# A change to a kernel

A Trainium2 kernel in raw Bass. Each change is traced through the code before it is run; then its result is given, and at the end why.

## The inputs

From the reference program:

~~~python
kernel_name = 'mk_cond_resid_d4_seqx_r2_c32cd9'
~~~

The reference program's inputs, by name, type and shape:

~~~text
x: float32 [2, 2048, 512]
cond_512: float32 [2, 256]
itok_BxS_0_999: int32 [2, 2048]
itok_BxS_0_4: int32 [2, 2048]
cond_64: float32 [2, 64]
fside_Bx32_0: float32 [2, 32]
mask_BxS_ik0: int32 [2, 2048]
L0_cond_k_aff_w: float32 [512, 256]
L0_cond_k_aff_b: float32 [512]
L0_cond_k_w: float32 [512, 512]
L0_cond_k_b: float32 [512]
L0_cond_o_aff_w: float32 [512, 256]
L0_cond_o_aff_b: float32 [512]
L0_cond_o_w: float32 [512, 512]
L0_cond_o_b: float32 [512]
L1_cond_W_dec: float32 [256, 15390]
L1_cond_b_dec: float32 [15390]
L1_cond_V: float32 [30, 512]
L2_cond_weight: float32 [512, 512]
L2_cond_bias: float32 [512]
L2_cond_affine_w: float32 [512, 256]
L2_cond_affine_b: float32 [512]
L3_cond_pw_g: float32 [500, 512]
L3_cond_pw_b: float32 [500, 512]
L3_cond_cp_g: float32 [5, 512]
L3_cond_cp_b: float32 [5, 512]
L3_cond_tm_g: float32 [5, 512]
L3_cond_tm_b: float32 [5, 512]
L3_cond_ms_g: float32 [3, 512]
L3_cond_ms_b: float32 [3, 512]
L3_cond_mem_W1: float32 [256, 512]
L3_cond_mem_b1: float32 [512]
L3_cond_mem_W2: float32 [512, 512]
L3_cond_mem_b2: float32 [512]
L3_cond_mem_g: float32 [512]
L3_cond_mem_be: float32 [512]
L3_cond_noi_W1: float32 [64, 512]
L3_cond_noi_b1: float32 [512]
L3_cond_noi_W2: float32 [512, 512]
L3_cond_noi_b2: float32 [512]
L3_cond_noi_g: float32 [512]
L3_cond_noi_be: float32 [512]
L3_cond_res_W1: float32 [32, 512]
L3_cond_res_b1: float32 [512]
L3_cond_res_W2: float32 [512, 512]
L3_cond_res_b2: float32 [512]
L3_cond_res_g: float32 [512]
L3_cond_res_be: float32 [512]
L3_cond_int_W1: float32 [3072, 512]
L3_cond_int_b1: float32 [512]
L3_cond_int_W2: float32 [512, 512]
L3_cond_int_b2: float32 [512]
L3_cond_int_g: float32 [512]
L3_cond_int_be: float32 [512]
L3_cond_aw: float32 [6]
~~~

## The kernel

This version passes the check below. Parts that the changes do not touch are left out, as marked.

~~~python
import numpy as np
import concourse.bass as bass
from concourse import mybir
from contextlib import ExitStack
F32 = mybir.dt.float32
F32R = mybir.dt.float32r
I32 = mybir.dt.int32
ALU = mybir.AluOpType
ACT = mybir.ActivationFunctionType
AX = mybir.AxisListType.X
B, N, F = 2, 2048, 512
P = 128
T = B * N // P
# ... lines 14 to 19 left out
S = 256
# ... lines 21 to 27 left out
LOW = 32
# ... lines 29 to 46 left out
SOFTMAX = ("mx", "low", "e", "total", "rinv", "a", "at")
# ... lines 48 to 75 left out
def order(engine):
    for s in range(-1, T + 1):
        yield "attend", s
    if engine == "ACT":
        yield "lift", 0
    yield "attend", T + 1
    yield "attend", T + 2
    if engine != "PE":
        yield "low_rank", 0
    yield "attend", T + 3
    yield "chunk", 0
    yield "attend", T + 4
    if engine == "SP":
        yield "refine", -2
    yield "split", "x"
    yield "chunk", 1
    yield "attend", T + 5
    yield "first_end", 2
    yield "split", "t"
    yield "chunk", 2
    yield "chunk", 3
    yield "attend", T + 6
    if engine == "POOL":
        yield "refine", -2
    if engine in ("ACT", "DVE"):
        yield "lift", 1
    yield "begin", 0
    yield "attend", T + 7
    yield "refine", -1
    if engine == "SP":
        yield "refine", 0
# ... lines 107 to 113 stand in the diff
    for kind, s in order(engine):
        if kind == "attend":
            attend(s, lambda o, s=s: 0 <= s - o < T)
            prepare(s)
        elif kind == "split":
            split(s)
        elif kind == "refine":
            refine(s, lambda o, s=s: 0 <= s - o < T)
        elif kind == "lift" and lift:
# ... lines 123 to 125 left out
        elif kind == "chunk" and chunk:
            chunk(0, s)
# ... lines 128 to 132 left out
def body(nc, sems, I, A, M, ident, cond, style_t, demod_t, wv, table_t, u_dram, a_dram, x1_dram, out):
# ... lines 134 to 143 left out
    x_in, xh, xl, kb, kt, k_diag, v, low_s, e, at, at_diag, om, oh, ol, xb = (
        A[n] for n in ("x_in", "xh", "xl", "kb", "kt", "k_diag", "v", "low", "e", "at", "at_diag", "om", "oh", "ol", "xb"))
    mx, total, rinv = A["mx"], A["total"], A["rinv"]
    cond_wide, u_row, u_got, u_t_room, v_rows, v_t, r_rows_room, a_buf, tab_part, fold = (
        A[n] for n in ("cond_wide", "u_row", "u_got", "u_t", "v_rows", "v_t", "r_rows", "a_buf", "tab_part", "fold"))
    u_t, r_rows = u_t_room[0:B * LOW, :], r_rows_room[0:B * LOW, :]
    aff, aff_bt, wsq, style2, stsq, vareps, minus_half, bias_t, last_w, last_b, last_u, last_m = (
        A[n] for n in ("aff2", "aff2_bt", "wsq2", "style2_t", "stsq2", "vareps2", "minus_half2", "bias2_t", "last_w", "last_b", "last_u", "last_m"))
    Wt, u_parts, v_parts, tab, tables = M["W"], M["u_parts"], M["v_parts"], M["tab"], M["tables"]
    scale2, bias2, bias1, codes, ids = (tables[n] for n in ("scale2", "bias2", "bias1", "codes", "ids"))
    half, xt, fh, fl, z, y, x3s, xn, h1, tt, ss, h, g_out, f2, o, path, comp, scal = (
        M[n] for n in ("half", "xt", "fh", "fl", "z", "y", "x3s", "xn", "h1", "tt", "ss", "h", "g_out", "f2", "o", "path", "comp", "scal"))
    out_raw, a_stage, b2, gain, shift, id_rows, one_hot, pid = (
        M[n] for n in ("out_raw", "a_stage", "b2", "gain", "shift", "id_rows", "one_hot", "pid"))
# ... lines 158 to 163 stand in the diff
    diag_k = (xb[2][:, :].rearrange("p (c q) -> p c q", c=C), v_rows[:, :].rearrange("p (c q) -> p c q", c=C))
    w_raw, w_sq = A["w_raw"], A["w_sq"]
    mlp_w1 = (raw[0][:, 0:2, :], raw[0][0:64, 2, :], raw[0][0:32, 3, :])
    mlp_w2 = raw[1:4]
    mlp_h1, mlp_h2, mlp_t = xb[0], xb[2], u_got[:, 0:C * MLP_ROWS].rearrange("p (c r) -> p c r", c=C)
    vec_b1, vec_b2, vec_g, vec_be = a_buf[0], a_buf[1], u_t_room, r_rows_room
    table_at = tab_part
    aff_kbt, stsq_ko, vareps_ko, half_ko = A["aff_kbt"], A["stsq_ko"], A["vareps_ko"], A["half_ko"]
# ... lines 172 to 178 left out
    with ExitStack() as ctx:
        _, ps, sem = allocator(nc, ctx, sems)
        with ExitStack() as early:
# ... lines 182 to 187 left out
            ps_o = ps0("ps_o", [P, F])
# ... lines 189 to 191 left out
        tp = [ps(f"tp{i}", [P, C, P]) for i in range(3)]
# ... lines 193 to 200 left out
        ps_h_t = ps_o[:, 0:C * MLP_ROWS].rearrange("p (c r) -> p c r", c=C)
        ps_rows_t = ps_o[:, 0:C * MLP_ROWS].rearrange("p (c r) -> p c r", c=C)
        ps_diag = (ps_o[:, :], ps_t[:, :, :].rearrange("p c q -> p (c q)"))
        ps_style_o = (ps_t[:, :, :].rearrange("p c q -> p (c q)"), ps_v[:, :, :, :].rearrange("p a h c -> p (a h c)"))
        x3_turned = tp[0][:, :, :].rearrange("p c q -> p (c q)")
        ps_style = ps_x[:, 0:C * B].rearrange("p (c b) -> p c b", c=C)
        ps_last = ps_x[0:B * LOW, C * B:C * B + B]
        ps_turned = ps_x[:, 0:C * B * LOW].rearrange("p (c k) -> p c k", c=C)
# ... lines 209 to 218 left out
        ones_ready = sem("ones_ready")
# ... lines 220 to 239 left out
        u_step = sem("u_step")
        r_step = sem("r_step")
        v_step = sem("v_step")
        demod2_step = sem("demod2_step")
# ... lines 244 to 280 left out
        bias_mm = sem("bias1_mm")
# ... lines 282 to 293 left out
        w_lo_ready = sem("w_lo_ready")
# ... lines 295 to 326 left out
        l3t_done = sem("l3t_done")
# ... lines 328 to 350 left out
        def _(sp):
# ... lines 352 to 472 left out
            def split(n):
                if n == "s":
                    for p in range(3):
                        count = len(range(p, T, 3))
                        if p == (T - 1) % 3:
                            sp.wait_ge(x1_ready, T)
                            sp.dma_start(x1_dram[GROUPS - 1, :, C - 1, :], xb[p][:, :]).then_inc(x1_stored[p], 16)
                    sp.wait_ge(o_done, T)
                    for tile, src in ((b2, "int_b2"), (gain, "int_g")):
                        sp.dma_start(tile[:, :], row(I[src], P)).then_inc(tables_in, 16)
# ... lines 483 to 489 left out
            def refine(s, has):
                g, k, ahead = front(s)
# ... lines 492 to 512 left out
            run_order("SP", attend, prepare, split, refine)
# ... lines 514 to 518 left out
            return mm
        def product_turned(out_ps, at_, w, x_hi, x_lo):
            terms = [(x, w_, c) for c in range(C) for x, w_ in ((x_hi, w[0]), (x_hi, w[1]), (x_lo, w[0]))]
            for n, (x, w_, c) in enumerate(terms):
                mm = nc.tensor.matmul(out_ps[:, :], w_[:, c, at_], x[:, c], start=n == 0, stop=n == len(terms) - 1)
            return mm
        def turn(src, bank):
            for c in range(C):
                mm = nc.tensor.transpose(bank[:, c, :], src[:, c * P:(c + 1) * P], ident[:, :])
# ... lines 528 to 533 stand in the diff
                for c in range(C):
                    mm = nc.tensor.matmul(ps_x[LOW * c:LOW * c + LOW, :], sq_wide[:, c, :], wsq_[:, c, :], start=True, stop=True)
                return mm
            def mix(s):
                t, p = s - 3, (s + 1) % 2
                pe.wait_ge(at_diag_ready, t + 1)
                pe.wait_ge(v_ready, t + 1)
                if later(t, 1):
                    pe.wait_ge(mix_step, nth(MIX, "back", t))
# ... lines 543 to 549 left out
            def project_o(s):
# ... lines 551 to 558 left out
                product_turned(ps_o, slice(fo * P, (fo + 1) * P), (wo_hi, wo_lo), oh[g % 2], ol[g % 2]).then_inc(o_done, 1)
# ... lines 560 to 563 left out
            def attend(s, has):
# ... lines 565 to 594 left out
                if has(1):
                    if later(s, 2):
                        pe.wait_ge(softmax_step, nth(SOFTMAX, "low", s - 1))
# ... lines 598 to 631 left out
            def fold_products(c):
# ... lines 633 to 637 left out
                for half in range(2):
                    cols = slice(half * F // 2, (half + 1) * F // 2)
                    for b, bank in enumerate((ps_x, ps_u)):
                        low = slice(b * LOW, (b + 1) * LOW)
                        mm = nc.tensor.matmul(bank[:, cols], u_t[low, c * P:(c + 1) * P], r_rows[low, cols], start=True, stop=True)
                        if half == 1:
                            mm.then_inc(a_mm, 1)
            def turn_rows(src, out_ps):
                for c in range(C):
                    mm = nc.tensor.transpose(out_ps[:, c, :], src[0:MLP_ROWS, c * P:(c + 1) * P], ident[0:MLP_ROWS, 0:MLP_ROWS])
# ... lines 648 to 656 stand in the diff
                if s == 0:
                    pe.wait_ge(diag_ready, 1)
                    nc.tensor.matmul(ps_diag[0], ones, diag_k[0], start=True, stop=True).then_inc(wide_mm, 1)
                    pe.wait_ge(mlp1_in, 16 * 5)
                    pe.wait_ge(cond_wide_ready, 1)
                    for c in range(S // P):
                        nc.tensor.matmul(ps_h[0:LOW, :], cond_wide[:, c, :], mlp_w1[0][:, c, :], start=c == 0, stop=c == S // P - 1)
                    nc.tensor.matmul(ps_h[LOW:2 * LOW, :], c64_wide[:, :], mlp_w1[1], start=True, stop=True)
                    nc.tensor.matmul(ps_h[2 * LOW:MLP_ROWS, :], c32_wide[:, :], mlp_w1[2], start=True, stop=True).then_inc(mlp_step, 1)
                    pe.wait_ge(diag_ready, 2)
                    nc.tensor.matmul(ps_diag[1], ones, diag_k[1], start=True, stop=True).then_inc(wide_mm, 1)
# ... lines 668 to 719 left out
                if s == 18:
                    pe.wait_ge(raw_in[3], 16)
                    pe.wait_ge(v_step, 3)
                    for c in range(C):
                        half = slice(B * LOW * (c % 2), B * LOW * (c % 2 + 1))
                        mm = nc.tensor.matmul(ps_x[half, :], v_t[:, c, :, :], raw[3][:, c, :], start=c < 2, stop=c >= 2)
# ... lines 726 to 733 left out
                if s == 23:
                    pe.wait_ge(raw_in[2], 16)
                    table_product(0, 2)
                    pe.wait_ge(u_step, 1)
                    pe.wait_ge(r_step, 3)
                    for c in range(C):
                        mm = nc.tensor.transpose(ps_turned[:, c, :], u_t[:, c * P:(c + 1) * P], ident[0:B * LOW, 0:B * LOW])
                    mm.then_inc(u_step, 1)
# ... lines 742 to 747 stand in the diff
                    row_sum(wsq).then_inc(demod2_step, 1)
# ... lines 749 to 754 stand in the diff
                        nc.tensor.matmul(ps_bias[:, 0, c, :], v_rows[0:LOW, c * P:(c + 1) * P], last_u[0:LOW, :], start=True, stop=True)
                    for c in range(C):
                        mm = nc.tensor.matmul(ps_bias[:, 1, c, :], r_rows[:, c * P:(c + 1) * P], last_m[:, :], start=True, stop=True)
                    mm.then_inc(bias_mm, 1)
                if FOLD_AT <= s < FOLD_AT + C:
                    fold_products(s - FOLD_AT)
                if s == 27:
                    pe.wait_ge(raw_in[1], 16 * 3)
# ... lines 763 to 768 left out
            def split(n):
                pass
            def chunk(g, fo):
                n = C * g + fo
                cols = slice(fo * P, (fo + 1) * P)
                if fo == 0:
                    pe.wait_ge(z_ready, g + 1)
                if later(n, 1):
                    pe.wait_ge(x2_ready, n)
                else:
                    pe.wait_ge(fold_step, 3)
                    pe.wait_ge(v_split, 2)
                nc.tensor.matmul(ps_v2[:, :], v_parts[:, cols], z[:, :], start=True, stop=True).then_inc(v_done, 1)
                if fo == 0 and g == SECOND:
                    pe.wait_ge(a_lo_ready, 2 * C)
                if later(n, 1):
                    pe.wait_ge(y_ready, n)
                else:
                    pe.wait_ge(k_step, nth(KEYS, "scaled", T))
                    pe.wait_ge(a_lo_ready, C)
                product_turned(ps_y, cols, Wt["2"], fh, fl).then_inc(l2_done, 1)
            def low_rank(g):
# ... lines 791 to 793 left out
                else:
                    pe.wait_ge(a_sum_ready, 2 * C - 1)
                    pe.wait_ge(u_step, 10)
                for n, x in enumerate((fh, fl)):
                    for j in range(C):
                        mm = nc.tensor.matmul(ps_z[:, :], u_parts[:, g // SECOND, j, :], x[:, j, :],
                                              start=n == 0 and j == 0, stop=n == 1 and j == C - 1)
                mm.then_inc(u_done, 1)
            def turn_x3(b):
# ... lines 803 to 806 left out
                else:
                    pe.wait_ge(softmax_step, nth(SOFTMAX, "low", T))
                for j in range(C):
                    mm = nc.tensor.transpose(tp[0][:, j, :], xt[q % 2][:, j, i * P:(i + 1) * P], ident[:, :])
                mm.then_inc(turned["x3"], 1)
            def x_product(c):
# ... lines 813 to 815 left out
                else:
                    pe.wait_ge(w_lo_ready, 1)
# ... lines 818 to 821 left out
            def refine(s, has):
                g, k, ahead = front(s)
                b, c, d = s + 1, s, s - 1
                if s == 0:
                    chunk(g, k - 1)
                if has(-1) and b > 0:
                    turn_x3(b)
                if has(0):
                    pe.wait_ge(t_ready, c + 1)
                    if later(c, 1):
                        pe.wait_ge(lo_ready["s"], c)
# ... lines 833 to 840 stand in the diff
                        pe.wait_ge(lo_ready["g"], d)
                    else:
                        pe.wait_ge(mix_step, nth(MIX, "back", T))
                    turn(g_out, tp[2]).then_inc(turned["g"], 1)
                if b == 0:
                    low_rank(g)
                    x_product(0)
                if has(0):
# ... lines 849 to 852 left out
                    turn(ss, tp[1]).then_inc(turned["s"], 1)
# ... lines 854 to 857 left out
                    turn(h, tp[0]).then_inc(turned["h"], 1)
                    if c == 0:
                        pe.wait_ge(w_lo_ready, 2)
                    product(ps_3, "t", Wt["t"], first=False, last=False).then_inc(l3t_done, 1)
                if ahead and k == 3:
                    chunk(g, 3)
                if has(1):
# ... lines 865 to 867 left out
                    else:
                        pe.wait_ge(w_lo_ready, 5)
                        pe.wait_ge(x1_ready, T)
                    product(ps_4, "g", Wt["out"]).then_inc(l4_done, 1)
                if has(0):
                    pe.wait_ge(lo_ready["s"], c + 1)
                    if c == 0:
                        pe.wait_ge(w_lo_ready, 3)
                    product(ps_3, "s", Wt["s"], first=False, last=False)
                if ahead and k == 0 and b > 0:
                    low_rank(g)
                if has(0):
                    pe.wait_ge(lo_ready["h"], c + 1)
                    if c == 0:
                        pe.wait_ge(w_lo_ready, 4)
# ... lines 883 to 887 left out
            run_order("PE", attend, prepare, split, refine, None, low_rank, chunk, begin)
        @block.scalar
        def _(act):
# ... lines 891 to 909 left out
            def attend(s, has):
# ... lines 911 to 918 left out
                if has(2):
                    t = s - 2
                    act.wait_ge(softmax_step, nth(SOFTMAX, "low", t + 1))
# ... lines 922 to 950 left out
            def prepare(s):
# ... lines 952 to 973 left out
                        if b == 0:
                            act.wait_ge(mlp_step, 2)
                            nc.scalar.activation(mlp_h1[0:MLP_ROWS, :], mlp_h1[0:MLP_ROWS, :], ACT.Silu).then_inc(mlp_step, 1)
                    act.wait_ge(aw_step, 2)
                    nc.scalar.activation(aw_exp[:, :], aw_low[:, :], ACT.Exp).then_inc(aw_step, 1)
                if 2 <= s < 2 + C:
                    act.wait_ge(wo_in, 16 * 2)
                    split_high(1, s - 2)
# ... lines 982 to 988 stand in the diff
                if s == 28:
                    act.wait_ge(u_step, 1)
                    act.wait_ge(tab_used, 6)
                    nc.scalar.activation(tab_part[:, :], ps_tab[:, :], ACT.Copy).then_inc(part_ready, 1)
            def split(n):
                w = Wt[n][0]
                if n == "x":
                    act.wait_ge(x_sum_ready, 3)
                    act.wait_ge(scores_done, T)
                    act.wait_ge(tab_used, 6)
                    nc.scalar.activation(w[:, :, :], raw[0][:, :, :], ACT.Copy).then_inc(w_hi_ready, 1)
                elif n == "t":
                    act.wait_ge(o_done, G * (GROUPS - 1))
                    act.wait_ge(raw_in[1], 16 * 3)
                    nc.scalar.activation(w[:, :, :], raw[1][:, :, :], ACT.Copy, scale=wv[:, 1:2]).then_inc(w_hi_ready, 1)
                elif n == "s":
                    act.wait_ge(o_done, T)
                    act.wait_ge(raw_in[2], 16 * 2)
                    nc.scalar.activation(w[:, :, :], raw[2][:, :, :], ACT.Copy, scale=wv[:, 5:6]).then_inc(w_hi_ready, 1)
                elif n == "h":
                    act.wait_ge(raw_in[3], 16 * 2)
                    act.wait_ge(w_lo_ready, 2)
# ... lines 1011 to 1017 stand in the diff
                if count > 0:
                    act.wait_ge(used, count)
                else:
                    act.wait_ge(o_done, T)
                nc.scalar.activation(hi[n][:, :, :], bank[:, :, :], ACT.Copy).then_inc(hi_ready[n], 1)
            def normalize(k, t, dst, src):
                act.wait_ge(norm_step[k], nth(NORM, "shift", t + 1) + (k == LN3 and t == T - 1))
                nc.scalar.activation(dst, src, ACT.Identity, bias=shift_n[:, k:k + 1], scale=rstd[:, k:k + 1]).then_inc(applied[k], 1)
# ... lines 1026 to 1028 left out
            def layer2_out(g, fo):
                n, b = C * g + fo, g // SECOND
                act.wait_ge(l2_done, n + 1)
                if later(n, 1):
                    act.wait_ge(x3_ready, n)
                else:
                    act.wait_ge(fold_step, 1)
                    act.wait_ge(const_ready, 4)
                nc.scalar.activation(y[:, :], ps_y[:, :], ACT.Identity, bias=bias2[:, fo, b:b + 1],
                                     scale=scale2[:, fo, b:b + 1]).then_inc(y_ready, 1)
# ... lines 1039 to 1048 left out
            def low_rank(g):
# ... lines 1050 to 1055 left out
                else:
                    act.wait_ge(v_split, 2)
                    act.wait_ge(bias_mm, 1)
                nc.scalar.activation(z[:, :], ps_z[:, :], ACT.Copy).then_inc(z_hi_ready, 1)
            def begin():
# ... lines 1061 to 1064 left out
                split("h")
                act.wait_ge(k_done, T)
                normalize(LN1, 0, xn[:, :], x3_turned)
            def refine(s, has):
                g, k, ahead = front(s)
                b, c, d, f = s + 1, s, s - 1, s - 2
                if b == 0:
                    low_rank(g)
                    split("s")
                if has(1):
                    act.wait_ge(l3_done, d + 1)
                    if later(d, 1):
                        act.wait_ge(turned["g"], d)
# ... lines 1078 to 1083 stand in the diff
                    normalize(LN3, f, f2[:, :], f2[:, :])
                if has(-1) and b > 0:
                    act.wait_ge(h1_ready, b)
# ... lines 1087 to 1093 stand in the diff
                if has(0):
                    high("s", c, tp[1], l3_done, c)
                if d == T - 1:
                    act.wait_ge(norm_step[LN3], nth(NORM, "var", T) + 1)
# ... lines 1098 to 1109 stand in the diff
                    act.wait_ge(l3x_done, b)
                    nc.scalar.activation(hi["x3"][:, :, :], xt[q % 2][:, :, i * P:(i + 1) * P], ACT.Copy).then_inc(hi_ready["x3"], 1)
                if ahead and k == 0 and b > 0:
                    low_rank(g)
            run_order("ACT", attend, prepare, split, refine, lift, low_rank, layer2_out, begin)
        @block.vector
        def _(dve):
# ... lines 1117 to 1123 stand in the diff
            dve.wait_ge(style_k_in, 16 * 3)
            nc.vector.tensor_copy(cond_wide[:, :, 0:B], cond[:, :, :]).then_inc(cond_wide_ready, 1)
            def style_of(j, sums, step):
                dve.wait_ge(style_step, step)
                nc.vector.tensor_tensor(style_t[:, j, :, :], sums, aff_kbt[:, j, :].unsqueeze(2).to_broadcast((P, C, B)),
                                        ALU.add).then_inc(style_step, 1)
                dve.wait_ge(style_step, step + 1)
                nc.vector.tensor_tensor(sq_wide[:, :, 0:B], style_t[:, j, :, :], style_t[:, j, :, :], ALU.mult).then_inc(style_step, 1)
            def split_low(j, c):
                dve.wait_ge(wsplit_hi[j], c + 1)
                nc.vector.tensor_tensor((wk_lo, wo_lo)[j][:, c, :], w_raw[j][:, c, :], (wk_hi, wo_hi)[j][:, c, :].bitcast(F32),
                                        ALU.subtract).then_inc(wsplit_lo[j], 1)
# ... lines 1136 to 1142 left out
            def low_o(t):
                g, j = divmod(t, G)
                dve.wait_ge(oh_ready, t + 1)
                nc.vector.tensor_tensor(ol[g % 2][:, :, j, :], ps_t[:, :, :], oh[g % 2][:, :, j, :].bitcast(F32), ALU.subtract).then_inc(ol_ready, 1)
            def x1_end(s):
                n = s - O_AT
                g, fo = divmod(n, G)
                b = g * G // TB
                dve.wait_ge(o_done, n + 1)
                dve.wait_ge(xb_ready, n + 1)
                if n == 0:
                    dve.wait_ge(demod_ready, 3)
# ... lines 1155 to 1162 stand in the diff
                    if later(t, 1):
                        dve.wait_ge(softmax_step, nth(SOFTMAX, "low", t))
                    nc.vector.reduce_max(mx[:, :], ps_s[:, :, :], axis=AX).then_inc(softmax_step, 1)
                    dve.wait_ge(softmax_step, nth(SOFTMAX, "mx", t + 1))
                    if later(t, 1):
                        dve.wait_ge(softmax_step, nth(SOFTMAX, "e", t))
                    nc.vector.tensor_tensor(low_s[:, :, :], ps_s[:, :, :], mx[:, :].unsqueeze(2).to_broadcast((P, PR, D)),
                                            ALU.subtract).then_inc(softmax_step, 1)
# ... lines 1171 to 1185 left out
                        dve.wait_ge(softmax_step, nth(SOFTMAX, "a", t))
                    nc.vector.reciprocal(rinv[:, :], total[:, :]).then_inc(softmax_step, 1)
                if s == T + 1:
                    x1_end(s)
                if has(0):
                    dve.wait_ge(k_done, s + 1)
                    if later(s, 1):
                        dve.wait_ge(k_step, nth(KEYS, "turned", s))
# ... lines 1194 to 1199 stand in the diff
                    if later(t, 1):
                        dve.wait_ge(at_diag_ready, t)
                    nc.vector.transpose(at[:, :, :], e[:, :, :]).then_inc(softmax_step, 1)
                if s == T + 1:
                    lift(0)
                if has(0):
                    dve.wait_ge(k_step, nth(KEYS, "biased", s + 1))
                    if later(s, 2):
# ... lines 1208 to 1212 left out
                if has(-1):
                    t = s + 1
                    dve.wait_ge(xh_ready, t + 1)
                    nc.vector.tensor_tensor(xl[:, :, :], x_in[t % 2][:, :, :], xh[:, :, :].bitcast(F32), ALU.subtract).then_inc(xl_ready, 1)
                if s == T + 2:
                    low_o(T - 1)
            def fold_low(c):
                dve.wait_ge(a_hi_ready, c + 1)
                nc.vector.tensor_tensor(Wt["2"][1][:, c, :], a_buf[0][:, :], Wt["2"][0][:, c, :].bitcast(F32),
                                        ALU.subtract).then_inc(a_lo_ready, 1)
            def fold_sum(b, c):
                dve.wait_ge(a_mm, 2 * c + b + 1)
                if later(c, 1):
                    if b == 0:
                        dve.wait_ge(a_lo_ready, c)
                    else:
# ... lines 1229 to 1234 stand in the diff
                    dve.wait_ge(aw_step, 6)
                for j, item in enumerate(((0, 1, 5), (2, 3, 4))[n]):
                    nc.vector.tensor_scalar(table_t[:, item, :, :], ps_rows_t[:, :, LOW * j:LOW * j + TABLE], wv[:, item:item + 1], None,
                                            ALU.mult).then_inc(table_ready, 1)
            def prepare(s):
                m = slice(0, MLP_ROWS)
                if s == -1:
                    dve.wait_ge(consts_in, 16 * 4)
# ... lines 1243 to 1249 left out
                if s == 0:
                    dve.wait_ge(ones_ready, 1)
                    for b in range(B):
                        nc.vector.tensor_scalar(select[:, b, :], ones, pick[:, B + b:B + b + 1], None, ALU.mult).then_inc(select_ready, 1)
# ... lines 1254 to 1258 left out
                    nc.vector.tensor_scalar(aw_low[:, :], aw[:, :], aw_max[:, 0:1], None, ALU.subtract).then_inc(aw_step, 1)
# ... lines 1260 to 1285 left out
                if s == 3:
                    table_rows_t(0)
                    dve.wait_ge(mlp_step, 11)
                    nc.vector.tensor_scalar(mlp_h2[m, :], mlp_h2[m, :], mlp_mv[m, 0:1], mlp_rstd[m, :], ALU.subtract, ALU.mult).then_inc(mlp_step, 1)
# ... lines 1290 to 1302 left out
                if s == 8:
# ... lines 1304 to 1306 left out
                    for b in range(B):
                        rows = slice(b * LOW, (b + 1) * LOW)
                        nc.vector.tensor_copy(last_m[rows, b:b + 1], last_u[rows, b:b + 1]).then_inc(style_ready, 1)
                    nc.vector.tensor_tensor(sq_wide[:, :, 0:B], style2[:, :, :], style2[:, :, :], ALU.mult).then_inc(style_ready, 1)
                if s == 10:
                    dve.wait_ge(v_step, 1)
                    for b in range(B):
                        nc.vector.tensor_tensor(v_t[:, :, b, :], ps_v_t, style2[:, :, b].unsqueeze(2).to_broadcast((P, C, LOW)),
                                                ALU.mult).then_inc(v_step, 1)
                if s == 11:
                    nc.vector.tensor_copy(v_parts[:, :], v_rows[:, :]).then_inc(v_split, 1)
                    dve.wait_ge(v_split, 1)
                    nc.vector.tensor_tensor(v_parts[64:96, :], v_rows[64:96, :], v_parts[64:96, :].bitcast(F32), ALU.subtract).then_inc(v_split, 1)
# ... lines 1320 to 1323 left out
                    dve.wait_ge(tab_used, 1)
                    nc.vector.tensor_scalar(flat(raw[0]), flat(raw[0]), wv[:, 2:3], None, ALU.mult).then_inc(x_sum_ready, 1)
                if s == 22:
                    dve.wait_ge(tab_used, 2)
                    dve.wait_ge(x_sum_ready, 1)
                    nc.vector.scalar_tensor_tensor(flat(raw[0]), flat(raw[1]), wv[:, 3:4], flat(raw[0]), ALU.mult, ALU.add).then_inc(x_sum_ready, 1)
                if s == 22:
                    dve.wait_ge(u_back, 16 * B)
# ... lines 1332 to 1355 stand in the diff
                    dve.wait_ge(const_ready, 3)
                    nc.vector.tensor_tensor(bias2[:, :, :], bias2[:, :, :], bias_t[:, :].unsqueeze(2).to_broadcast((P, C, B)),
                                            ALU.add).then_inc(const_ready, 1)
                if FOLD_AT <= s < FOLD_AT + C:
                    fold_sum(1, s - FOLD_AT)
                if FOLD_AT < s <= FOLD_AT + C:
                    fold_low(s - FOLD_AT - 1)
                if FOLD_AT <= s < FOLD_AT + C:
                    fold_sum(0, s - FOLD_AT)
                if s == FOLD_AT + C:
# ... lines 1366 to 1368 left out
                    nc.vector.tensor_tensor(tab[LOW:LOW + TABLE, :], ps_x[0:TABLE, :], tab[0:TABLE, :].bitcast(F32), ALU.subtract).then_inc(fold_step, 1)
            def split(n):
                dve.wait_ge(w_hi_ready, SPLITS.index(n) + 1)
                w_hi, w_lo = Wt[n]
                if n == "h":
                    dve.wait_ge(w_lo_ready, 2)
                if n == "out":
                    dve.wait_ge(w_lo_ready, 4)
                if n in block_of:
                    item = block_of[n]
                    nc.vector.scalar_tensor_tensor(flat(w_lo), flat(staged_raw[n]), wv[:, item:item + 1], flat(w_hi).bitcast(F32),
                                                   ALU.mult, ALU.subtract).then_inc(w_lo_ready, 1)
                else:
                    nc.vector.tensor_tensor(flat(w_lo), flat(staged_raw[n]), flat(w_hi).bitcast(F32), ALU.subtract).then_inc(w_lo_ready, 1)
            def low(n, t, bank):
                dve.wait_ge(hi_ready[n], t + 1)
                nc.vector.tensor_tensor(lo[n][:, :, :], bank[:, :, :], hi[n][:, :, :].bitcast(F32), ALU.subtract).then_inc(lo_ready[n], 1)
# ... lines 1386 to 1402 left out
            def layer1_end(g, fo):
                n, b = C * g + fo, g // SECOND
                dve.wait_ge(v_done, n + 1)
                if n == 0:
                    dve.wait_ge(const_ready, 4)
                nc.vector.scalar_tensor_tensor(xt[g % 2][:, fo, :], ps_v2[:, :], bias1[:, fo, b:b + 1], xt[g % 2][:, fo, :],
                                               ALU.add, ALU.add).then_inc(x2_ready, 1)
            def second_low(j):
                dve.wait_ge(a_hi_ready, C + j + 1)
                nc.vector.tensor_tensor(Wt["2"][1][:, j, :], a_stage[j % 2][:, :], Wt["2"][0][:, j, :].bitcast(F32),
                                        ALU.subtract).then_inc(a_lo_ready, 1)
# ... lines 1414 to 1420 left out
            def lift(g):
                dve.wait_ge(x1_hi_ready, g + 1)
                nc.vector.tensor_tensor(fl[:, :, :], xt[g % 2][:, :, :], fh[:, :, :].bitcast(F32), ALU.subtract).then_inc(x1_lo_ready, 1)
# ... lines 1424 to 1426 left out
            def low_rank(g):
# ... lines 1428 to 1431 left out
                nc.vector.tensor_tensor(z[32:64, :], ps_z[32:64, :], z[32:64, :].bitcast(F32), ALU.subtract).then_inc(z_ready, 1)
            def layer_ends(g, fo):
                if fo != 2:
                    layer1_end(g, fo)
                layer2_end(g, fo)
            def x3_low(b):
                q, i = divmod(b, G)
                dve.wait_ge(hi_ready["x3"], b + 1)
                nc.vector.tensor_tensor(lo["x3"][:, :, :], xt[q % 2][:, :, i * P:(i + 1) * P], hi["x3"][:, :, :].bitcast(F32),
                                        ALU.subtract).then_inc(lo_ready["x3"], 1)
            def first_norm(b):
                dve.wait_ge(turned["x3"], b + 1)
                moments(LN1, b, x3_turned)
                if b == 1:
                    low("t", 0, tp[1])
# ... lines 1447 to 1460 left out
            def refine(s, has):
                g, k, ahead = front(s)
                b, c, d, f = s + 1, s, s - 1, s - 2
                if has(2):
                    shifts(LN3, f)
                if f == T - 1:
                    dve.wait_ge(fn_ready, T)
                    dve.wait_ge(tables_in, 16 * 3)
                    nc.vector.tensor_tensor(f2[:, :], f2[:, :], gain[:, :], ALU.mult).then_inc(fg_ready, 1)
# ... lines 1470 to 1475 stand in the diff
                    split("s")
# ... lines 1477 to 1483 stand in the diff
                if has(0):
# ... lines 1485 to 1490 stand in the diff
                    dve.wait_ge(h1b_ready, b + 1)
                    moments(LN2, b, h1[:, :])
                if has(0):
                    dve.wait_ge(rows_in, 16 * (c + 1))
                    if later(c, 1):
                        dve.wait_ge(l3_done, c)
                    nc.vector.tensor_scalar(one_hot[:, :], id_rows[:, :], codes[:, 0:1], None, ALU.is_equal).then_inc(hot_ready, 1)
                if has(-1):
                    shifts(LN2, b)
                if ahead and k == 0 and g >= 2:
                    lift(g)
# ... lines 1502 to 1508 stand in the diff
                    if later(d, 1):
                        dve.wait_ge(o_ready, d)
                    else:
                        dve.wait_ge(tables_in, 16 * 3)
                    nc.vector.tensor_tensor(f2[:, :], ps_4[:, :], b2[:, :], ALU.add).then_inc(f2_ready, 1)
                    dve.wait_ge(f2_ready, d + 1)
                    moments(LN3, d, f2[:, :])
                if d == T - 1:
# ... lines 1517 to 1520 left out
                if ahead and k == 0 and b > 0:
                    low_rank(g)
            run_order("DVE", attend, prepare, split, refine, lift, low_rank, layer_ends, begin, layer1_end)
        @block.gpsimd
        def _(pool):
# ... lines 1526 to 1562 left out
            def prepare(s):
# ... lines 1564 to 1582 left out
                if s == 5:
                    pool.wait_ge(wide_mm, B)
                    nc.gpsimd.memset(v_rows[:, :], 0.0).then_inc(pads_zero, 1)
                    pool.wait_ge(rows_turned, 1)
                    nc.gpsimd.memset(tab_part[:, :], 0.0).then_inc(pads_zero, 1)
                if s == 9:
                    pool.wait_ge(mlp_step, 6)
                    nc.gpsimd.memset(u_got[:, :], 0.0).then_inc(pads_zero, 1)
                    nc.gpsimd.memset(tab[:, :].bitcast(F32), 0.0)
# ... lines 1592 to 1598 stand in the diff
                pass
            def power(k, t):
                pool.wait_ge(norm_step[k], nth(NORM, "var", t + 1))
                if later(t, 1):
                    pool.wait_ge(norm_step[k], nth(NORM, "shift", t))
                    pool.wait_ge(applied[k], t)
                nc.gpsimd.tensor_tensor(rstd[:, k:k + 1], var_eps[:, k:k + 1], half[:, :], ALU.pow).then_inc(norm_step[k], 1)
            def refine(s, has):
                b, d, f, ahead = s + 1, s - 1, s - 2, s + 2
# ... lines 1608 to 1642 left out
                if ahead == 1:
                    power(LN1, 1)
                if has(-2):
                    if later(ahead, 1):
                        pool.wait_ge(path_in, 16 * ahead)
                        pool.wait_ge(comp_in, 16 * ahead)
                        pool.wait_ge(scal_in, 16 * ahead)
                    else:
                        pool.wait_ge(small_in, 16 * 8)
                    nc.gpsimd.tensor_copy(pid[:, :], ids[:, :, ahead]).then_inc(pid_ready, 1)
                    pool.wait_ge(pid_ready, ahead + 1)
                    if later(ahead, 1):
                        pool.wait_ge(h1b_ready, ahead)
                        pool.wait_ge(s_ready, ahead)
                        pool.wait_ge(t_ready, ahead)
                        pool.wait_ge(h_ready, ahead)
# ... lines 1659 to 1666 left out
            run_order("POOL", attend, prepare, split, refine)
def program(nc, I, out):
# ... lines 1669 to 1671 left out
    with ExitStack() as ctx:
# ... lines 1673 to 1681 left out
        A, M = {}, {}
# ... lines 1683 to 1693 left out
        u_parts = sb("u_parts", [P, B, C, P], F32R)
# ... lines 1695 to 1702 left out
        Wt = {"2": [sb(f"w2_{part}", [P, C, F], F32R) for part in ("high", "low")]}
        with ExitStack() as first:
# ... lines 1705 to 1718 left out
            A["v_t"] = sb1("v_t", [P, C, B, LOW])
# ... lines 1720 to 1727 left out
            A["low"] = sb1("low", [P, PR, D])
# ... lines 1729 to 1742 left out
        for n in ("h", "out"):
            Wt[n] = [sb(f"w{n}_{part}", [P, C, F], F32R) for part in ("high", "low")]
# ... lines 1745 to 1766 left out
        Wt["x"] = [sb(f"wx_{part}", [P, C, F], F32R) for part in ("high", "low")]
# ... lines 1768 to 1775 left out
        for n in ("t", "s"):
            Wt[n] = [sb(f"w{n}_{part}", [P, C, F], F32R) for part in ("high", "low")]
# ... lines 1778 to 1781 left out
        M |= {"W": Wt, "u_parts": u_parts, "v_parts": v_parts, "tab": tab, "tables": tables}
        staged(nc, body, I, A, M, ident, cond, style_t, demod_t, wv, table_t, u_dram, a_dram, x1_dram, out)
def kernel(x, cond_512, itok_BxS_0_999, itok_BxS_0_4, cond_64, fside_Bx32_0, mask_BxS_ik0, **w):
# ... lines 1785 to 1793 left out
    for at in (0, LOW):
        for first, count, what in ((TABLE_BATCH, B, batch), (TABLE_COMP, 5, comps), (TABLE_SCALE, 3, scales)):
            id_rows[:, at + first:at + first + count, :] = what[:, None, :]
            codes[at + first:at + first + count, 0] = np.arange(count)
    table_rows = np.zeros((MLP_ROWS, F), np.float32)
    for at, block, name in ((TABLE_COMP, 0, "cp_b"), (TABLE_COMP, 1, "tm_b"), (TABLE_SCALE, 2, "ms_b")):
        rows = np.asarray(w[f"L3_cond_{name}"])
        table_rows[LOW * block + at:LOW * block + at + len(rows)] = rows
# ... lines 1802 to 1815 left out
    arrays = {
# ... lines 1817 to 1845 left out
        "mask_l": np.stack([np.ones(P, np.float32), sign]),
# ... lines 1847 to 1853 left out
    I = {k: nc.dram_tensor(f"in_{k}", a.shape, mybir.dt.from_np(a.dtype), kind="ExternalInput").ap() for k, a in arrays.items()}
# ... lines 1855 to 1858 left out
~~~

## The check

Each version is built for the chip and then run in the instruction-level simulator with its race detector on. The run must end, and the outputs must be finite and agree with the reference within bounds. A version can fail by a data race, a semaphore race, a deadlock, NaN or inf, wrong values, a read of memory that it has not written, or a refusal by the build. The simulator fills memory that was never written with NaN and refuses most reads of bytes that still belong to an earlier tile.

## Change 1, to the kernel above

~~~diff
--- before.py
+++ after.py
@@ -107,7 +107,6 @@
         yield "split", "s"
     else:
         yield "refine", 0
-    yield "split", "out"
     for s in range(1, T + 2):
         yield "refine", s
 def run_order(engine, attend, prepare, split, refine, lift=None, low_rank=None, chunk=None, begin=None, first_end=None):
@@ -158,6 +157,7 @@
     stats, mean_var, var_eps, inverse, rstd, shift_n = (M[n] for n in ("stats", "mean_var", "var_eps", "inverse", "rstd", "shift_n"))
     hi, lo = M["hi"], M["lo"]
     ones = v_t[:, :, :, :].rearrange("p c b k -> p (c b k)")[:, 0:P]
+    all_ones = v_t[:, :, :, :].rearrange("p c b k -> p (c b k)")
     pick, select, sq_wide, row_sums = A["pick"], A["select"], A["sq_wide"], u_row
     affs = (wsq[:, 0:2, :], wsq[:, 2:4, :])
     aff_ob = om
@@ -528,6 +528,11 @@
             return mm
         @block.tensor
         def _(pe):
+            def keep_busy(bank, count):
+                for i in range(count):
+                    nc.tensor.matmul(bank[:, 0:2 * P], ones, all_ones, start=True, stop=True)
+            pe.wait_ge(ones_ready, 1)
+            keep_busy(ps_o, 5)
             pe.wait_ge(style_k_in, 16 * 3)
             styles_turned(nc, ps_first, affs[0], cond).then_inc(style_step, 1)
             def row_sum(wsq_):
@@ -648,9 +653,11 @@
                 return mm
             def prepare(s):
                 if s == -1:
+                    keep_busy(ps_o, 4)
                     pe.wait_ge(style_step, 3)
                     pe.wait_ge(square_ready[0], C)
                     row_sum(w_sq[0]).then_inc(squares_step, 1)
+                    keep_busy(ps_o, 1)
                     pe.wait_ge(consts_in, 16 * 4)
                     pe.wait_ge(squares_step, 2)
                     column_sum().then_inc(squares_step, 1)
@@ -742,6 +749,7 @@
                 if s == 24:
                     pe.wait_ge(raw_in[1], 16 * 2)
                     table_product(4, 3)
+                if s == 25:
                     pe.wait_ge(u_step, 10)
                     pe.wait_ge(wsq_ready, 1)
                     pe.wait_ge(style_ready, 4)
@@ -749,6 +757,7 @@
                 if s == 26:
                     pe.wait_ge(raw_in[2], 16 * 2)
                     table_product(5, 4)
+                if s == 28:
                     pe.wait_ge(demod2_step, 2)
                     column_sum().then_inc(demod2_step, 1)
                     for c in range(C):
@@ -833,8 +842,8 @@
                     else:
                         pe.wait_ge(v_ready, T)
                     turn(tt, tp[1]).then_inc(turned["t"], 1)
-                if ahead and k >= 1 and s != 0:
-                    chunk(g, k - 1)
+                if ahead and k >= 1 and s != 1:
+                    chunk(g, k if s == 0 else k - 1)
                 if has(1):
                     pe.wait_ge(g_ready, d + 1)
                     if later(d, 1):
@@ -982,7 +991,7 @@
                 if s == 19:
                     act.wait_ge(r_step, 1)
                     nc.scalar.activation(r_rows[:, :], ps_x[0:B * LOW, :], ACT.Copy).then_inc(r_step, 1)
-                if s == 25:
+                if s == 26:
                     act.wait_ge(demod2_step, 1)
                     act.wait_ge(u_stored, 16 * RANK)
                     nc.scalar.activation(row_sums[:, :], ps_x[:, :], ACT.Copy).then_inc(demod2_step, 1)
@@ -1011,7 +1020,7 @@
                     nc.scalar.activation(w[:, :, :], raw[3][:, :, :], ACT.Copy, scale=wv[:, 0:1]).then_inc(w_hi_ready, 1)
                 else:
                     act.wait_ge(out_raw_in, 16)
-                    act.wait_ge(w_lo_ready, 4)
+                    act.wait_ge(w_lo_ready, 3)
                     nc.scalar.activation(w[:, :, :], out_raw[:, :, :], ACT.Copy).then_inc(w_hi_ready, 1)
             def high(n, t, bank, used, count):
                 act.wait_ge(turned[n], t + 1)
@@ -1078,6 +1087,8 @@
                     else:
                         act.wait_ge(w_lo_ready, 5)
                     nc.scalar.activation(g_out[:, :], ps_3[:, :], ACT.Silu).then_inc(g_ready, 1)
+                if s == 0:
+                    layer2_out(g, k - 1)
                 if has(0):
                     high("t", c, tp[1], l3_done, c)
                 if has(2):
@@ -1087,7 +1098,7 @@
                     act.wait_ge(t_ready, b)
                     act.wait_ge(s_ready, b)
                     normalize(LN1, b, xn[:, :], x3_turned)
-                if ahead and k >= 1:
+                if ahead and k >= 1 and s != 0:
                     layer2_out(g, k - 1)
                 if has(1):
                     high("g", d, tp[2], l4_done, d)
@@ -1098,12 +1109,15 @@
                     nc.scalar.activation(rstd[:, LN3:LN3 + 1], inverse[:, :], ACT.Sqrt).then_inc(norm_step[LN3], 1)
                 if ahead and k == 0 and g >= 2:
                     lift(g)
+                if c == 0:
+                    high("h", 0, tp[0], l3t_done, 1)
+                    split("out")
                 if has(-1):
                     act.wait_ge(h1b_ready, b + 1)
                     normalize(LN2, b, h1[:, :], h1[:, :])
                 if ahead and k == 3:
                     layer2_out(g, 3)
-                if has(0):
+                if has(0) and c > 0:
                     high("h", c, tp[0], l3t_done, c + 1)
                 if has(-1) and b > 0:
                     q, i = divmod(b, G)
@@ -1117,7 +1131,7 @@
             nc.vector.memset(half_ko[:, :, :, :], -0.5)
             nc.vector.memset(minus_half[:, :, :], -0.5)
             nc.vector.memset(half[:, :], -0.5)
-            nc.vector.memset(ones, 1.0).then_inc(ones_ready, 1)
+            nc.vector.memset(all_ones, 1.0).then_inc(ones_ready, 1)
             for d in k_diag:
                 nc.vector.memset(d[:, :, :, :], 0.0).then_inc(diag_zero, 1)
             dve.wait_ge(pads_zero, 1)
@@ -1155,8 +1169,6 @@
                 nc.vector.scalar_tensor_tensor(xb[n % 3][:, :], ps_o[:, :], demod_t[:, 1, fo, b:b + 1], xb[n % 3][:, :],
                                                ALU.mult, ALU.add).then_inc(x1_ready, 1)
             def attend(s, has):
-                if has(4) and s != T + 3:
-                    low_o(s - 4)
                 if has(2):
                     t = s - 2
                     dve.wait_ge(scores_done, t + 1)
@@ -1194,6 +1206,8 @@
                     if s % TB == 0:
                         dve.wait_ge(demod_bc_ready, s // TB + 1)
                     nc.vector.tensor_tensor(kb[:, :], ps_k[:, :], bc[:, DEMOD_K, s // TB, :], ALU.mult).then_inc(k_step, 1)
+                if has(4) and s != T + 3:
+                    low_o(s - 4)
                 if has(2):
                     t = s - 2
                     dve.wait_ge(softmax_step, nth(SOFTMAX, "a", t + 1))
@@ -1229,6 +1243,13 @@
                         dve.wait_ge(a_stored[(c - 1) % 2], 16 * ((c + 1) // 2))
                 nc.vector.scalar_tensor_tensor(a_buf[b][:, :], raw[3][:, c, :], style2[:, c, b:b + 1], (ps_x, ps_u)[b][:, :],
                                                ALU.mult, ALU.add).then_inc(a_sum_ready, 1)
+            def split_u(b):
+                rows = ps_turned[:, :, b * LOW:(b + 1) * LOW]
+                for k in range(3):
+                    nc.vector.tensor_copy(u_parts[:, b, :, k * LOW:(k + 1) * LOW], rows).then_inc(u_step, 1)
+                dve.wait_ge(u_step, 2 + 4 * b + 3)
+                nc.vector.tensor_tensor(u_parts[:, b, :, 3 * LOW:4 * LOW], rows, u_parts[:, b, :, 0:LOW].bitcast(F32),
+                                        ALU.subtract).then_inc(u_step, 1)
             def table_rows_t(n):
                 dve.wait_ge(rows_turned, n + 1)
                 if n == 0:
@@ -1332,24 +1353,20 @@
                     nc.vector.tensor_tensor(u_t[:, :], u_got[0:B * LOW, :], tab_part[0:B * LOW, :], ALU.add).then_inc(u_step, 1)
                 if s == 23:
                     dve.wait_ge(u_step, 2)
-                    for b in range(B):
-                        for k in range(3):
-                            nc.vector.tensor_copy(u_parts[:, b, :, k * LOW:(k + 1) * LOW], ps_turned[:, :, b * LOW:(b + 1) * LOW]).then_inc(u_step, 1)
-                    dve.wait_ge(u_step, 8)
-                    for b in range(B):
-                        nc.vector.tensor_tensor(u_parts[:, b, :, 3 * LOW:4 * LOW], ps_turned[:, :, b * LOW:(b + 1) * LOW],
-                                                u_parts[:, b, :, 0:LOW].bitcast(F32), ALU.subtract).then_inc(u_step, 1)
+                    split_u(0)
+                if s == 24:
+                    split_u(1)
                 if s == 25:
                     dve.wait_ge(tab_used, 4)
                     dve.wait_ge(x_sum_ready, 2)
                     nc.vector.scalar_tensor_tensor(flat(raw[0]), flat(raw[1]), wv[:, 4:5], flat(raw[0]), ALU.mult, ALU.add).then_inc(x_sum_ready, 1)
-                if s == 27:
+                if s == 28:
                     dve.wait_ge(demod2_step, 3)
                     nc.vector.tensor_scalar(vareps[:, :, :], ps_first, 1e-8, None, ALU.add).then_inc(demod2_step, 1)
                     dve.wait_ge(bias_mm, 1)
                     nc.vector.tensor_copy(bias1[:, :, :], ps_bias[:, 0, :, :]).then_inc(const_ready, 1)
                     nc.vector.tensor_copy(bias2[:, :, :], ps_bias[:, 1, :, :]).then_inc(const_ready, 1)
-                if s == 28:
+                if s == T + 2:
                     dve.wait_ge(demod2_step, 5)
                     dve.wait_ge(const_ready, 2)
                     nc.vector.tensor_tensor(bias2[:, :, :], bias2[:, :, :], scale2[:, :, :], ALU.mult).then_inc(const_ready, 1)
@@ -1470,6 +1487,8 @@
                     dve.wait_ge(fg_ready, T)
                     dve.wait_ge(stored, 16 * f)
                     nc.vector.tensor_tensor(o[:, :], f2[:, :], x3s[f % 4][:, :], ALU.add).then_inc(o_ready, 1)
+                if s == 0:
+                    layer1_end(g, k - 1)
                 if has(-1) and b > 0:
                     first_norm(b)
                 if c == 0:
@@ -1477,7 +1496,8 @@
                 if has(0) and c > 0:
                     low("t", c, tp[1])
                 if ahead and k >= 1:
-                    layer1_end(g, k - 1)
+                    if s != 0:
+                        layer1_end(g, k - 1)
                     layer2_end(g, k - 1)
                 if has(1):
                     low("g", d, tp[2])
@@ -1485,6 +1505,8 @@
                     low("s", c, tp[1])
                 if c == 0:
                     split("h")
+                    low("h", 0, tp[0])
+                    split("out")
                 if b == 0:
                     low_rank(g)
                 if has(-1):
@@ -1502,7 +1524,7 @@
                 if ahead and k == 3:
                     layer1_end(g, 3)
                     layer2_end(g, 3)
-                if has(0):
+                if has(0) and c > 0:
                     low("h", c, tp[0])
                 if has(1):
                     dve.wait_ge(l4_done, d + 1)
@@ -1592,7 +1614,7 @@
                 if s == 20:
                     pool.wait_ge(raw_in[3], 16)
                     nc.gpsimd.tensor_tensor(wsq[:, :, :], raw[3][:, :, :], raw[3][:, :, :], ALU.mult).then_inc(wsq_ready, 1)
-                if s == 27:
+                if s == 28:
                     pool.wait_ge(demod2_step, 4)
                     nc.gpsimd.tensor_tensor(scale2[:, :, :], vareps[:, :, :], minus_half[:, :, :], ALU.pow).then_inc(demod2_step, 1)
             def split(n):
~~~

### Trace

1. Hunks in order.
- `order`: `split "out"` is dropped for every engine.
- `all_ones`: the whole of `v_t`, 4*2*32 = 256 columns.
- PE: `keep_busy` into `ps_o[:, 0:256]`, 5+4+1 matmuls.
- PE prepare: row_sum moves 24→25, column_sum and bias products 26→28. ACT row sum copy moves 25→26, DVE vareps/bias copies 27→28, Pool pow 27→28, DVE bias2 28→T+2.
- PE refine: `chunk(g,k)` moves from s=1 to s=0.
- ACT: split("out") waits `w_lo_ready` 3, not 4. `layer2_out` goes early at s=0. `high("h",0)` and `split("out")` go before LN2.
- DVE: wider memset, `low_o` moved within attend, `split_u(b)`, early `layer1_end`, `low("h",0)` and `split("out")` moved up.

2. Are the `keep_busy` operands written and legal? `nc.vector.memset(all_ones, 1.0).then_inc(ones_ready, 1)` covers all 256 columns, and PE waits `ones_ready` 1 first. The output is 256 fp32 = 1 KiB of one 2 KiB bank, `start=True`. The next writer of `v_t` is DVE at s=10, behind `dve.wait_ge(v_step, 1)`, which comes after PE's s=-1 work.

3. Does `keep_busy` destroy anything live in `ps_o`? The printed early users are `ps_diag[0]` at prepare(0), then the turned rows and project_o, all after s=-1. Style sums go to `ps_first`, `ps_t` and `ps_v`; row_sum goes to `ps_x`. PE writes complete in program order per the PSUM page of the Trainium skill, so later `start=True` writes replace the ones. No reader of `ps_o` is printed before s=0.

4. `split_u` counts. `u_step` is 2 after PE's transposes. b=0: copies give 3, 4, 5; the wait is 2+0+3 = 5; the subtraction gives 6. b=1: 7, 8, 9; wait 2+4+3 = 9; then 10. PE waits 10 before row_sum overwrites `ps_x`, which holds `ps_turned`. Nothing printed writes `ps_x` at s=24: table products at 23, 24 and 26 feed the table side. Closed by the 10.

5. `demod2_step` chain: PE s=25 gives 1; ACT s=26 waits 1, gives 2; PE s=28 waits 2, gives 3; DVE s=28 waits 3, gives 4; Pool s=28 waits 4, gives 5; DVE s=34 waits 5. No engine waits on a later position of another that waits back. `const_ready`: copies give 1 and 2 at s=28, then 3 and 4 at T+2. Consumers of 4 are `layer1_end` n=0 and `layer2_out` n=0 at `chunk 0`, after attend T+3. T+2 precedes them. Could fold_products need 3 or more at c=0? Its wait lines are left out. The later bias2 arithmetic touches no PSUM, so nothing printed demands it.

6. `low_o` now follows the `kb` product. It reads `ps_t` after `oh_ready` t+1. Could PE need `ol_ready` before `k_done` of the same s? O_AT is not printed; the last attend T+7 holding n=T-1 would give 8, so x1_end n=4g falls at s=4g+8 while low_o of tile 4g+3 falls at s=4g+7. The order of project_o and the K projection inside PE attend is left out, so this remains unproved. At s=T+1, x1_end n=25 uses group 6, whose tiles end at 27, already lowered at s=31.

7. Chunks at refine(0). `low_rank(1)` is at b==0, so k=0 at s=-1 and k=1 at s=0. PE: chunk(1,0) first, then turn_x3(1), turn(tt), then chunk(1,1). At s=1 (k=2) chunk(1,1) is skipped; at s=2 (k=3) come chunk(1,2) and chunk(1,3). Each is issued once.

8. Is chunk(1,1), n=5, fed? It waits `x2_ready` 5 and `y_ready` 5. DVE's `layer1_end(1,0)` is now near the start of refine(0) and needs `v_done` 5, from chunk(1,0). ACT's `layer2_out(1,0)` needs `l2_done` 5 and `x3_ready` 4, both available before `high("t",0)`. Without those two moves PE would stall ahead of `turn(ss)`; with them there is no cycle. At s=1 ACT and DVE do (1,1) in the ordinary place: `layer2_out` waits `x3_ready` 5 from DVE's `layer2_end(1,0)` at s=0. At s=2 chunk(1,2) waits `y_ready` 6, given by ACT at s=1. Counts and index order of `x2_ready` stay 5, 6, 7.

9. Early h. ACT: high t, normalize LN1 tile 1, high s, then `high("h", 0, tp[0], l3t_done, 1)`. PE's turn(h) needs `h_ready` 1. Pool's `wait_ge(h_ready, ahead)` with ahead=1 at s=-1 shows tile 0's h is finished around refine(-1). `tp[0]` needs LN1 of tile 1 applied, earlier on ACT. `l3t_done` 1 needs `lo_ready["t"]` 1 (DVE first_norm b==1) and `w_lo_ready` 2. DVE `low("h",0)` waits only for ACT's copy. Neither waits for LN2 of tile 1. The later calls are guarded by `c > 0`, so `hi_ready["h"]` counts once.

10. `split("out")`. ACT's w_hi order is x,t,s,h,out; h is in begin, so out is fifth. DVE's order is split h (w_lo 4), low h, split out (waits w_hi 5 and w_lo 4, gives 5). Does ACT's wait of 3 expose bytes? h waits 2 and the low half of out waits 4. Each weight is 4*512*4 = 8 KiB, the size of one `raw`. That is consistent with h high/low over raw[0]/raw[1] and out high/low over raw[2]/raw[3]. raw[2]'s last reader is split s, count 3; raw[3]'s is split h, count 4, held by DVE itself. The allocation lines are partly left out, so this is consistent rather than proved.

11. Who fills `out_raw`? ACT waits `out_raw_in` 16 before normalize LN2 of tile 1. The load's position is left out. If SP issued it after a wait on `hot_ready` 1 or on LN2 of tile 1, a cycle would form; the same holds if SP's split had a branch for "out", now never called. The printed SP branch is "s" alone, and PE and Pool splits do nothing. No printed line makes the fault.

12. Consumers: PE product out waits `w_lo_ready` 5 at has(1), s=1; ACT's `g_out` likewise. Both follow refine(0).

13. Forecast: all printed counters balance and the moved reads keep their guards. The riskiest access is ACT's early write of `Wt["out"][0]`, closed by `act.wait_ge(w_lo_ready, 3)` if it overlies raw[2]. Next is the unseen `out_raw` load, which could hang. A pass is expected, with deadlock the main alternative and a race second.

Verdict before the run: it passes the check (chance of passing: 70 in 100).

### Result

The version failed with a data race.

~~~text
PsumBankConflict: PSUM bank conflict (core 0): DVE READ(ps_x) and the earlier PE WRITE(ps_x) both use PSUM bank 7, partitions 0-31, and nothing orders them: the earlier instruction is PE instruction #1872 and engine DVE is only synchronized with PE instructions through #1868.
Prior Instruction I-2836 :  PE Matmult out=[dt.float32@ps_x_set+14:[[512, 128], [1, 2]]] in=[dt.float32@last_u_set:[[2, 32], [1, 2]], dt.float32@v_rows_set+384:[[512, 32], [1, 128]]] start_tensor_calc=True stop_tensor_calc=True tile_size=(32, 128) tile_position=(0, 0) 
Current Instruction I-9920 : DVE TensorScalarPtr wait:S[demod2_step]>=3 out=[dt.float32@vareps2_set:[[8, 128], [1, 8]]] in=[dt.float32@ps_x_set:[[512, 128], [1, 8]], 0.00000001] op0=AluOpType.add reverse0=False op1=AluOpType.bypass reverse1=False apply_transpose=False is_tensor_scalar_addr=False is_scalar_tensor_tensor=False is_tensor_tensor_scan=False negate_second_output=False  update:S[demod2_step]++1
~~~

## Trying a fix

DVE's `vareps` instruction reads `ps_x` columns 0-7 after only `demod2_step` 3. The prior PE write starts at `ps_x`+14 and reads `v_rows`+384: it is the `c` = 3 product into `ps_bias[:, 0, c, :]`. Count 3 comes from `column_sum`, so it covers PE #1868 but not the four following bias products, #1869 to #1872. The bytes differ, but the bank does not. The change put both sides in `prepare(28)`; before, PE worked at 26 and DVE at 27, where an intervening attend wait likely ordered them. The repair can make the first read wait for the last bias product, `bias_mm` 1. Moving the existing wait upward supplies that and keeps the new stages. The two bias copies already stand behind it; `row_sum` and its ACT copy are ordered by `demod2_step` 1 and 2.

~~~diff
--- before.py
+++ after.py
@@ -1363,6 +1363,6 @@
                 if s == 28:
                     dve.wait_ge(demod2_step, 3)
+                    dve.wait_ge(bias_mm, 1)
                     nc.vector.tensor_scalar(vareps[:, :, :], ps_first, 1e-8, None, ALU.add).then_inc(demod2_step, 1)
-                    dve.wait_ge(bias_mm, 1)
                     nc.vector.tensor_copy(bias1[:, :, :], ps_bias[:, 0, :, :]).then_inc(const_ready, 1)
                     nc.vector.tensor_copy(bias2[:, :, :], ps_bias[:, 1, :, :]).then_inc(const_ready, 1)
~~~

`bias_mm` 1 is raised by the last of the eight bias products, so every DVE read of this stage follows them. PE has no wait between `column_sum` and that increment, and DVE already waited for it next, so no cycle or count changes. The remaining risk is a second fault hidden so far: the left-out guard of `fold_products`, the `out_raw` load, or the early `split("out")` overlaying a live buffer. Chance of passing: 80 in 100.

The patched version passed the check.

The run confirms the ordering through `bias_mm` 1 and shows no second fault in the simulator; the patched version was not run on a chip. The patch cures the fault with one moved wait and keeps every part of the change. That an attend wait ordered the two sides before the change is inferred: DVE's wait is printed, but PE's `k_done` line is left out.

## Why change 1 failed

The rule comes from the PSUM page of the Trainium skill: two engines must be ordered per bank and quadrant, even when their columns differ. Before the change DVE's `dve.wait_ge(k_done, s + 1)` in attend 27 most likely ordered its read behind PE's prepare 26 (PE's own `k_done` line is left out). With both blocks at 28, that wait reaches only PE work from before prepare 28. A chip would be exposed too: a TensorE write overlapping a VectorE read of one bank and quadrant raises `PSUM_COLLISION` and can return wrong data.

The trace in hindsight. Step 5 went wrong. It counted "DVE s=28 waits 3, gives 4", found no cycle, and took a balanced counter as proof of a safe read. It did not ask what PE issues after the increment to 3, although the bias products and the late `dve.wait_ge(bias_mm, 1)` are both printed.

Step 1 had already recorded that PE moved 26→28 while DVE moved 27→28. The lost one-step gap was therefore on the page, but no step used it. Step 13's "the moved reads keep their guards" is false: this read had leaned on that gap. Its ranking put the `Wt["out"][0]` write and a hang first.

Step 10 also has a false order, harmless here: ACT calls `split("h")` in `begin`, which comes before `split("s")` in refine(-1), so ACT's splits run x, t, h, s, out. The fifth place of out still holds.

The counts of step 4 and the chunk order of step 8 hold, and so does the `demod2_step` arithmetic of step 5. The possible hang over `out_raw` did not occur in the patched version.

To carry over. When a block that reads or writes PSUM moves relative to another engine's block, list that engine's accesses to the same bank and quadrant, including those issued after the increment the moved block waits for. Check that each is ordered either before or after the moved access, even where the columns are disjoint.
